# A change to a kernel

A Trainium2 kernel in raw Bass. Each change is traced through the code before it is run; then its result is given, and at the end why.

## The inputs

From the reference program:

~~~python
kernel_name = 'mk_pixart_resid_d4_seqx_r8_5deb8b'
~~~

The reference program's inputs, by name, type and shape:

~~~text
x: float32 [4, 512, 128]
ctx_1024: float32 [4, 77, 128]
condB_tau: float32 [4]
fside_BxS2_0: float32 [4, 77]
condB_pt: float32 [4]
_lenS2: int32 [4]
L0_xcond_Wq: float32 [128, 128]
L0_xcond_bq: float32 [128]
L0_xcond_Wk: float32 [128, 128]
L0_xcond_bk: float32 [128]
L0_xcond_Wv: float32 [128, 128]
L0_xcond_bv: float32 [128]
L0_xcond_Wo: float32 [128, 128]
L0_xcond_bo: float32 [128]
L0_ffn_router_w: float32 [128, 16]
L0_ffn_router_b: float32 [16]
L0_ffn_w1: float32 [16, 128, 256]
L0_ffn_b1: float32 [16, 256]
L0_ffn_w2: float32 [16, 256, 128]
L0_ffn_b2: float32 [16, 128]
L1_xcond_Wq: float32 [128, 128]
L1_xcond_bq: float32 [128]
L1_xcond_Wk: float32 [128, 128]
L1_xcond_bk: float32 [128]
L1_xcond_Wv: float32 [128, 128]
L1_xcond_bv: float32 [128]
L1_xcond_Wo: float32 [128, 128]
L1_xcond_bo: float32 [128]
L1_ffn_Wr: float32 [128, 8]
L1_ffn_br: float32 [8]
L1_ffn_W1: float32 [8, 128, 256]
L1_ffn_b1: float32 [8, 256]
L1_ffn_W2: float32 [8, 256, 128]
L1_ffn_b2: float32 [8, 128]
L2_xcond_W_a: float32 [128, 128]
L2_xcond_W_c: float32 [128, 256]
L2_ffn_in_proj_w: float32 [384, 128]
L2_ffn_in_proj_b: float32 [384]
L2_ffn_out_w: float32 [128, 128]
L2_ffn_out_b: float32 [128]
L2_ffn_ln1_g: float32 [128]
L2_ffn_ln1_b: float32 [128]
L2_ffn_router_w: float32 [8, 128]
L2_ffn_router_b: float32 [8]
L2_ffn_w1: float32 [8, 128, 128]
L2_ffn_b1: float32 [8, 128]
L2_ffn_w2: float32 [8, 128, 128]
L2_ffn_b2: float32 [8, 128]
L2_ffn_ln2_g: float32 [128]
L2_ffn_ln2_b: float32 [128]
L3_xcond_Wq: float32 [128, 128]
L3_xcond_bq: float32 [128]
L3_xcond_Wk: float32 [128, 128]
L3_xcond_bk: float32 [128]
L3_xcond_Wv: float32 [128, 128]
L3_xcond_bv: float32 [128]
L3_xcond_Wo: float32 [128, 128]
L3_xcond_bo: float32 [128]
L3_ffn_gate_w: float32 [16, 128]
L3_ffn_gate_bias: float32 [16]
L3_ffn_w1: float32 [16, 64, 128]
L3_ffn_w2: float32 [16, 128, 64]
L3_ffn_w3: float32 [16, 64, 128]
L3_ffn_ws1: float32 [64, 128]
L3_ffn_ws2: float32 [128, 64]
L3_ffn_ws3: float32 [64, 128]
~~~

## The kernel

This version passes the check below. Parts that the changes do not touch are left out, as marked.

~~~python
from contextlib import ExitStack
import numpy as np
import concourse.bass as bass
from concourse import mybir
from concourse.alu_op_type import AluOpType as ALU
F32 = mybir.dt.float32
BF16 = mybir.dt.bfloat16
U32 = mybir.dt.uint32
I32 = mybir.dt.int32
ACT = mybir.ActivationFunctionType
AX = mybir.AxisListType
P = 128
NB = 4
SQ = 512
TPB = SQ // P
NT = NB * TPB
SK = 77
CK = NB * SK
NH = 16
DK = P // NH
NG = 4
HPG = NH // NG
PAIRS = NH // 2
# ... lines 24 to 27 left out
ATTN, MOE, LOCAL, MHA, GLU = "attn", "moe", "local", "mha", "glu"
LAYERS = [ATTN, MOE, ATTN, MOE, LOCAL, MHA, ATTN, GLU]
NL = len(LAYERS)
ATTN_NO = {0: 0, 2: 1, 6: 2}
EXPERTS = {1: 16, 3: 8, 5: 8, 7: 16}
HIDDEN_CHUNKS = {1: 2, 3: 2, 5: 1}
GLU_PAIRS = 9
# ... lines 35 to 43 left out
for _name, _n in (("ident", 128), ("head_mask", HPG), ("low_rows", 1), ("high_rows", 1), ("pick_head", NH),
# ... lines 45 to 55 left out
ACC = ("acc0", "acc1")
BANK = {"wide0": 0, "wide1": 2, "small0": 4, "small1": 5, "acc0": 6, "acc1": 7}
def num_row(h):
    return 32 * (h % 4) + 8 * ((h // 4) % 2) + 16 * (h // 8)
class Slots:
    def __init__(self, made, read):
        self.made, self.read = made, read
# ... lines 63 to 72 left out
    def before(self, job):
        slot, n = self.where[job]
        return (self.read[slot], n - 1) if n > 1 else None
    def is_made(self, job):
        slot, n = self.where[job]
        return self.made[slot], n
    def is_read(self, job):
        slot, n = self.where[job]
        return self.read[slot], n
    def bank(self, job):
        return BANK[self.where[job][0]]
def build(nc, A, out):
    with ExitStack() as ctx:
# ... lines 86 to 89 left out
        PS = ctx.enter_context(nc.psum_tensor("psum_all", [P, 8, 512], F32))
        X = sb("x_resid", [P, NT, P])
        XN = sb("x_normed", [P, NT, P])
        XT = sb("x_turned", [P, NB, SQ])
# ... lines 94 to 117 left out
        LCTX = w2[3][:, :, :, :].rearrange("p e c d -> p (e c d)").rearrange("p (t j d) -> p t j d", t=NB, j=TPB)
# ... lines 119 to 125 left out
        att = sb("att", [P, 6, SQ])
        spare = att[:, :, :].rearrange("p a b -> p (a b)")
        kf, kr = spare[:, 0:CK], spare[:, CK:2 * CK]
        kparts = spare[:, 2 * CK:2 * CK + 3 * CK // 2].bitcast(BF16).rearrange("p (j s) -> p j s", j=3)
        KB = spare[:, 1078:1078 + 3 * HPG * CK // 2].bitcast(BF16).rearrange("p (j h s) -> p j h s", j=3, h=HPG)
# ... lines 131 to 135 left out
        V2 = sb("v2", [SK, NB, NH, 32])
        tscale = sb("tscale", [P, NB])
        QS = 3
# ... lines 139 to 146 left out
        ES = 3
        HS = 3
        hT = sb("hT", [P, HS, 2, SQ])
        Eexp = hT[0:SK, :, :, :]
# ... lines 151 to 154 left out
        LS = (T2[:, 0:2, :, :].rearrange("p a b c -> p (a b c)").bitcast(F32)[:, 0:NB * TPB * SK]
# ... lines 156 to 174 left out
        def const(name, n=P):
            a, b = CONSTS[name]
            return consts[0:n, a:b]
# ... lines 178 to 183 left out
        slots = Slots({s: sem(f"made_{s}") for s in BANK}, {s: sem(f"read_{s}") for s in BANK})
# ... lines 185 to 206 left out
        s_prod = sem("att_out_ready")
# ... lines 208 to 217 left out
        s_lp = sem("local_probs_ready")
        s_p5 = sem("qk_products_ready")
        s_s5 = sem("mha_shifted_ready")
        s_e5 = sem("mha_exps_ready")
        s_c5 = sem("mha_ctx_ready")
        s_h5 = sem("h_ready")
        s_pin = sem("qkv_ready")
        s_actc = sem("act_chain")
        s_dve = [sem(f"dve_chain{i}") for i in range(NL + 1)]
        s_pv = sem("values_summed")
        s_yglu = sem("glu_summed")
        units = [(L, b) for L in range(NL) for b in range(NB)]
        attn_units = [(L, b) for L, b in units if LAYERS[L] == ATTN]
        n_attn = {u: i for i, u in enumerate(attn_units)}
        moe_units = [(L, b) for L, b in units if LAYERS[L] in (MOE, MHA, GLU)]
        n_moe = {u: i for i, u in enumerate(moe_units)}
        exp_units = [u for u in moe_units if LAYERS[u[0]] == MOE]
        n_exp = {u: i for i, u in enumerate(exp_units)}
        def steps_of(L):
            return PAIRS if LAYERS[L] == ATTN else GLU_PAIRS if LAYERS[L] == GLU else EXPERTS[L]
        def following(u):
            L, b = u
            if b < NB - 1:
                return (L, b + 1)
            return (L + 1, 0) if L + 1 < NL and LAYERS[L + 1] not in (LOCAL, MHA) else None
        def after_next(u):
# ... lines 244 to 262 stand in the diff
        for L, b in units:
            if LAYERS[L] == LOCAL:
                if b == 0:
                    norms += [("in", L, c) for c in range(NB)]
# ... lines 267 to 283 stand in the diff
                eng.wait_ge(s_yglu, (GLU_PAIRS - 1) * b + p + 1)
            else:
                eng.wait_ge(*slots.is_made(("Y", 7, b)))
        block = ctx.enter_context(nc.Block())
        @block.tensor
        def _(pe):
            def start(job, kind):
                slots.take(job, kind)
                w = slots.before(job)
                if w:
                    pe.wait_ge(*w)
                return slots.bank(job)
            def finish(job, ins):
                ins.then_inc(slots.is_made(job)[0], 1)
            def have(job):
                pe.wait_ge(*slots.is_read(job))
            def turn(job, src, ready, value):
                pe.wait_ge(ready, value)
                k = start(job, SMALL)
                for i in range(TPB):
                    mm = pe.transpose(PS[:, k, 128 * i:128 * i + 128], src[:, i, :], ident)
                finish(job, mm)
            def front(L, b):
                turn(("T", L, b), XN[:, TPB * b:TPB * b + TPB, :], s_xn, n_in[L, b])
            def k_prep(a):
                pe.wait_ge(s_w["a"], 16 * 2)
                pe.wait_ge(s_c, 16 * 8)
                k = start(("K", a), SMALL)
                finish(("K", a), pe.matmul(PS[:, k, 0:CK], wattn[:, a, 1, :], ctxT[:, :], start=True, stop=True))
                k = start(("V", a), SMALL)
                for b in range(NB):
                    mm = pe.matmul(PS[0:SK, k, 128 * b:128 * b + 128], ctxT[:, SK * b:SK * b + SK],
                                   wattn[:, a, 2, :], start=True, stop=True)
                finish(("V", a), mm)
            def project_q(L, b):
                have(("T", L, b))
                k = start(("Q", L, b), SMALL)
                finish(("Q", L, b), pe.matmul(PS[:, k, :], wattn[:, ATTN_NO[L], 0, :], XT[:, b, :],
                                              start=True, stop=True))
            def max_scores(L, b, i):
                u = n_attn[L, b]
# ... lines 325 to 330 left out
                for g in range(NG):
                    k = start(("M", L, b, i, g), SMALL)
                    o = PS[:, k, 0:HPG * SK].rearrange("p (h s) -> p h s", h=HPG)
                    finish(("M", L, b, i, g),
                           pe.matmul(o, T1[:, u % QS, g, 128 * i:128 * i + 128],
                                     KS1[:, HPG * g:HPG * g + HPG, SK * b:SK * b + SK], start=True, stop=True))
            def turn_max(L, b):
                u = n_attn[L, b]
                pe.wait_ge(s_nmx, u + 1)
                k = start(("MT", L, b), SMALL)
                for i in range(TPB):
                    mm = pe.transpose(PS[0:2 * NH, k, 128 * i:128 * i + 128], nmx2[:, u % 2, i, :], ident)
                finish(("MT", L, b), mm)
            def attn_unit(L, b, hook):
                u = n_attn[L, b]
                def scores(p):
                    k = start(("S", L, b, p), WIDE)
                    for y in range(2):
                        h = 2 * p + y
                        keys = slice(SK * b, SK * b + SK)
                        pe.matmul(PS[0:SK, k + y, :], KS1[:, h, keys], T1[:, u % QS, h // HPG, :],
                                  start=True, stop=False)
                        mm = pe.matmul(PS[0:SK, k + y, :], KS2[:, h, keys], T2[:, u % QS, h // HPG, :],
                                       start=False, stop=True)
                    finish(("S", L, b, p), mm)
                have(("MT", L, b))
                pe.wait_ge(s_t2[u], 16 * 12)
                pe.wait_ge(s_v2, ATTN_NO[L] + 1)
# ... lines 359 to 376 stand in the diff
            def attn_out(L, b):
                pe.wait_ge(s_prod, n_attn[L, b] + 1)
                k = start(("O", L, b), SMALL)
                for i in range(TPB):
                    mm = pe.matmul(PS[:, k, 128 * i:128 * i + 128], att[:, 5, 128 * i:128 * i + 128],
                                   wattn[:, ATTN_NO[L], 3, :], start=True, stop=True)
                finish(("O", L, b), mm)
            def route(L, b):
                have(("T2" if LAYERS[L] == MHA else "T", L, b))
                k = start(("R", L, b), SMALL)
                for i in range(TPB):
                    mm = pe.matmul(PS[:, k, 16 * i:16 * i + EXPERTS[L]], XT[:, b, 128 * i:128 * i + 128], rw[L],
                                   start=True, stop=True)
                finish(("R", L, b), mm)
            def turn_combine(L, b):
                n = n_moe[L, b]
                pe.wait_ge(s_cw, n + 1)
                k = start(("CT", L, b), SMALL)
                for i in range(TPB):
                    if LAYERS[L] == GLU:
                        mm = pe.transpose(PS[0:64, k, 128 * i:128 * i + 128], c7[:, b % 2, i, :], ident)
                    else:
                        mm = pe.transpose(PS[0:EXPERTS[L], k, 128 * i:128 * i + 128],
                                          C[:, TPB * b + i, 0:EXPERTS[L]], ident)
                finish(("CT", L, b), mm)
            def moe_unit(L, b, hook):
                E, NC = EXPERTS[L], HIDDEN_CHUNKS[L]
                pe.wait_ge(s_w[f"m{L}"], 16 * 3)
                def hidden(e):
                    k = start(("H", L, b, e), WIDE)
                    for c in range(NC):
                        mm = pe.matmul(PS[:, k + c, :], w1[L][:, e, 128 * c:128 * c + 128], XT[:, b, :],
                                       start=True, stop=True)
                    finish(("H", L, b, e), mm)
                hidden(0)
                have(("CT", L, b))
                k = start(("B2", L, b), ACC)
                for i in range(TPB):
                    mm = pe.matmul(PS[:, k, 128 * i:128 * i + 128], cT[0:E, b % 2, 128 * i:128 * i + 128],
                                   b2[L][:, :], start=True, stop=True)
                finish(("B2", L, b), mm)
                for e in range(E):
                    if e + 1 < E:
                        hidden(e + 1)
                    k = start(("Y", L, b, e), ACC)
                    have(("H", L, b, e))
                    hs = (E * b + e) % HS
                    for i in range(TPB):
                        for c in range(NC):
                            mm = pe.matmul(PS[:, k, 128 * i:128 * i + 128],
                                           hT[:, hs, c, 128 * i:128 * i + 128],
                                           w2[L][:, e, c, :], start=(c == 0), stop=(c == NC - 1))
                    finish(("Y", L, b, e), mm)
                    hook(e)
            def glu_unit(L, b, hook):
                pe.wait_ge(s_w["m7"], 16 * 3)
                pe.wait_ge(s_ones, 3)
                def hidden(p):
                    k = start(("H", L, b, p), WIDE)
                    pe.matmul(PS[:, k, :], w1[7][:, p, :], XT[:, b, :], start=True, stop=True)
                    finish(("H", L, b, p),
                           pe.matmul(PS[:, k + 1, :], w3_7[:, p, :], XT[:, b, :], start=True, stop=True))
                    k = start(("CB", L, b, p), SMALL)
                    finish(("CB", L, b, p), pe.matmul(PS[:, k, :], pick7[:, 128 * p:128 * p + 128],
                                                      cT7[:, b % 2, :], start=True, stop=True))
                have(("CT", L, b))
                hidden(0)
                for p in range(GLU_PAIRS):
                    if p + 1 < GLU_PAIRS:
                        hidden(p + 1)
                    if p == 0:
                        k = start(("Y", L, b), ACC)
                    have(("CB", L, b, p))
                    for i in range(TPB):
                        mm = pe.matmul(PS[:, k, 128 * i:128 * i + 128], gl[:, (GLU_PAIRS * b + p) % 3, 1, 128 * i:128 * i + 128],
                                       w2[7][:, p, :], start=(p == 0 and i == 0), stop=(p == GLU_PAIRS - 1),
                                       skip_group_check=True)
                    if p == GLU_PAIRS - 1:
                        finish(("Y", L, b), mm)
                    else:
                        mm.then_inc(s_yglu, 1)
                    hook(p)
            def local_layer(L):
                for b in range(NB):
                    front(L, b)
                pe.wait_ge(s_w["loc"], 16)
                k = start(("E4",), SMALL)
                finish(("E4",), pe.matmul(PS[:, k, 0:CK], wloc[:, 0, :], ctxT[:, :], start=True, stop=True))
                for b in range(NB):
                    have(("T", L, b))
                    have(("E4",))
                    k = start(("LS", b), SMALL)
                    for i in range(TPB):
                        mm = pe.matmul(PS[:, k, SK * i:SK * i + SK], XT[:, b, 128 * i:128 * i + 128],
                                       Eloc[:, SK * b:SK * b + SK], start=True, stop=True)
                    finish(("LS", b), mm)
                for b in range(NB):
                    pe.wait_ge(s_lp, b + 1)
                    k = start(("LT", b), SMALL)
                    for i in range(TPB):
                        mm = pe.transpose(PS[0:SK, k, 128 * i:128 * i + 128], LS[:, b, i, :], ident)
                    finish(("LT", b), mm)
                pe.wait_ge(s_gc, 1)
                for b in range(NB):
                    have(("LT", b))
                    k = start(("LC", b), SMALL)
                    finish(("LC", b), pe.matmul(PS[:, k, :], Gc[:, b, :], LPT[0:SK, b, :],
                                                start=True, stop=True))
                for b in range(NB):
                    have(("LC", b))
                    k = start(("LO", b), SMALL)
                    for i in range(TPB):
# ... lines 489 to 491 left out
                        mm = pe.matmul(o, XT[:, b, 128 * i:128 * i + 128], wloc[:, 2, :], start=False, stop=True)
                    finish(("LO", b), mm)
            def mha_layer(L):
                for b in range(NB):
                    front(L, b)
                pe.wait_ge(s_w["m5"], 16 * 3)
                for b in range(NB):
                    have(("T", L, b))
                    for i in range(TPB):
                        k = start(("QKV", b, i), SMALL)
                        finish(("QKV", b, i), pe.matmul(PS[:, k, 0:3 * P], XT[:, b, 128 * i:128 * i + 128],
                                                        win5[:, 0:3 * P], start=True, stop=True))
                pe.wait_ge(s_c5, TPB)
                for b in range(NB):
                    k = start(("AT", b), SMALL)
                    for i in range(TPB):
                        mm = pe.transpose(PS[:, k, 128 * i:128 * i + 128], LCTX[:, b, i, :], ident)
                    finish(("AT", b), mm)
                    have(("AT", b))
                    k = start(("AO", b), SMALL)
                    for i in range(TPB):
                        mm = pe.matmul(PS[:, k, 128 * i:128 * i + 128],
                                       hT[:, b % HS, b // HS, 128 * i:128 * i + 128],
                                       win5[:, 3 * P:4 * P], start=True, stop=True)
                    finish(("AO", b), mm)
                mha_front(L, 0)
                route(L, 0)
                turn_combine(L, 0)
            def mha_front(L, b):
                turn(("T2", L, b), H5[:, TPB * b:TPB * b + TPB, :], s_h5, b + 1)
            def stage_of(stage, L, b):
                if stage == "front":
                    (mha_front if LAYERS[L] == MHA else front)(L, b)
                elif stage == "Q":
                    project_q(L, b)
                elif stage == "MT":
                    turn_max(L, b)
                elif stage == "R":
                    route(L, b)
                elif stage == "CT":
                    turn_combine(L, b)
                else:
                    max_scores(L, b, int(stage[1]))
            k_prep(0)
            for x in BEFORE:
                stage_of(*x)
            for n, (L, b) in enumerate(units):
                if LAYERS[L] == LOCAL:
                    if b == 0:
                        local_layer(L)
# ... lines 542 to 554 stand in the diff
                    if step == 3 and (L, b) == (3, 1):
                        k_prep(2)
                {ATTN: attn_unit, MOE: moe_unit, MHA: moe_unit, GLU: glu_unit}[LAYERS[L]](L, b, hook)
        @block.vector
        def _(dve):
            count = [0] * (NL + 1)
            stage = [0]
            def link(ins):
                j = stage[0]
                count[j] += 1
                ins.then_inc(s_dve[j], 1)
                dve.wait_ge(s_dve[j], count[j])
            def made(job):
                dve.wait_ge(*slots.is_made(job))
                return slots.bank(job)
            def read(job, ins):
                ins.then_inc(slots.is_read(job)[0], 1)
            def settled(job):
                dve.wait_ge(*slots.is_read(job))
            def norm(which, L, b, src, dst, post=None):
                n = norms.index((which, L, b))
                if n >= 1:
                    dve.wait_ge(s_stat, n)
                for i in range(TPB):
                    ins = dve.bn_stats(stats[:, i, :], src[:, i, :])
                link(ins)
# ... lines 581 to 585 left out
                for i in range(TPB):
                    ins = dve.tensor_scalar(dst[:, i, :], src[:, i, :], mv[:, n % 2, i, 0:1], rstd[:, n % 2, i:i + 1],
                                            ALU.subtract, ALU.mult)
# ... lines 589 to 594 left out
            def front(L, b):
# ... lines 596 to 598 left out
            def delta_parts():
                link(dve.tensor_scalar(drow[:, 1, :], drow[:, 0, :], ATT_SCALE, None, ALU.mult))
# ... lines 601 to 604 left out
            def k_prep(a):
                k = made(("K", a))
                read(("K", a), dve.tensor_scalar(kf[:, :], PS[:, k, 0:CK], col(f"bk{a}"), None, ALU.add))
                settled(("K", a))
# ... lines 609 to 614 left out
                mask = const("head_mask")
                for j in range(3):
                    for h in range(HPG):
                        ins = dve.tensor_scalar(KB[:, j, h, :], kparts[:, j, :], mask[:, h:h + 1], None, ALU.mult)
                ins.then_inc(s_kb, 1)
                k = made(("V", a))
# ... lines 621 to 623 left out
                for half in range(2):
                    for sub in range(2):
                        hs = slice(8 * half + 4 * sub, 8 * half + 4 * sub + 4)
                        c0 = 16 * half + 8 * sub
                        for b in range(NB):
                            ins = dve.tensor_tensor(V2[:, b, hs, c0:c0 + DK], v[:, b, hs, :], bias[:, hs, :], ALU.add)
                read(("V", a), ins)
                settled(("V", a))
                dve.engine_nop().then_inc(s_v2, 1)
            def split_q(L, b):
                u = n_attn[L, b]
                k = made(("Q", L, b))
                if u:
                    dve.wait_ge(s_q3, u)
                read(("Q", L, b), dve.tensor_scalar(qf[:, :], PS[:, k, :], col(f"bq{ATTN_NO[L]}"), tscale[:, b:b + 1],
                                                    ALU.add, ALU.mult))
                settled(("Q", L, b))
                if u:
                    dve.wait_ge(s_t1[u - 1], 16 * 12)
                    dve.wait_ge(s_t2[u - 1], 16 * 12)
                q = qparts
                link(dve.tensor_copy(q[:, 0, :], qf[:, :]))
                link(dve.tensor_tensor(qr[:, :], qf[:, :], q[:, 0, :], ALU.subtract))
                link(dve.tensor_copy(q[:, 1, :], qr[:, :]))
                dve.tensor_tensor(q[:, 2, :], qr[:, :], q[:, 1, :], ALU.subtract).then_inc(s_q3, 1)
            def max_scores(L, b, i):
                u = n_attn[L, b]
                if u >= 1 and i == 0:
                    dve.wait_ge(s_nmx, u)
                for g in range(NG):
                    job = ("M", L, b, i, g)
                    k = made(job)
                    read(job, dve.tensor_reduce(nmx[:, u % 2, i, HPG * g:HPG * g + HPG],
                                                PS[:, k, 0:HPG * SK].rearrange("p (h s) -> p h s", h=HPG),
                                                AX.X, ALU.max, negate=True))
            def max_parts(L, b):
                u = n_attn[L, b]
                settled(("M", L, b, TPB - 1, NG - 2))
                settled(("M", L, b, TPB - 1, NG - 1))
                m = nmx[:, u % 2, :, :]
                link(dve.tensor_copy(nmxh[:, :, :], m))
                dve.tensor_copy(nmx2[:, u % 2, :, 0:NH], nmxh[:, :, :])
                dve.tensor_tensor(nmx2[:, u % 2, :, NH:2 * NH], m, nmxh[:, :, :], ALU.subtract).then_inc(s_nmx, 1)
# ... lines 667 to 677 stand in the diff
            def divide_heads(L, b):
                u = n_attn[L, b]
                settled(("PV", L, b, 1))
                dve.wait_ge(s_R, u + 1)
                link(dve.stream_shuffle(att[:, 0, :], att[:, 4, :], [(i + 16) % 32 for i in range(32)]))
                dve.tensor_tensor(att[:, 5, :], att[:, 3, :], att[:, 0, :], ALU.mult).then_inc(s_prod, 1)
            def add_out(L, b):
                k = made(("O", L, b))
                dve.wait_ge(s_bo, n_attn[L, b] + 1)
                x = tiles(X, b)
                read(("O", L, b), dve.tensor_tensor(x, PS[:, k, :].rearrange("p (i d) -> p i d", i=TPB), x, ALU.add))
                settled(("O", L, b))
            def spread(ap, n):
                return ap.unsqueeze(len(ap.shape)).to_broadcast(list(ap.shape) + [n])
            def over(ap, n):
                return ap.unsqueeze(1).to_broadcast([ap.shape[0], n] + list(ap.shape[1:]))
            def top(values, n=16):
                for i in range(TPB):
                    ins = dve.max(v8[:, i, :], values[:, i, 0:n])
                link(ins)
                for i in range(TPB):
                    ins = dve.max_index(i8[:, i, :], v8[:, i, :], values[:, i, 0:n])
                link(ins)
                link(dve.tensor_copy(if8[:, :, :], i8[:, :, :]))
            def chosen(dst, K, n):
                io = const("iota16")[:, 0:n]
                for i in range(TPB):
                    ins = dve.tensor_tensor(oh[:, i, 0:K, 0:n], over(io, K), spread(if8[:, i, 0:K], n), ALU.is_equal)
# ... lines 706 to 709 left out
            def logits_of(L, b):
                k = made(("R", L, b))
                E = EXPERTS[L]
                z = PS[:, k, 0:16 * TPB].rearrange("p (i e) -> p i e", i=TPB)[:, :, 0:E]
                read(("R", L, b), dve.tensor_tensor(lg[:, :, 0:E], z, over(row(f"rb{L}"), TPB), ALU.add))
                settled(("R", L, b))
                return lg[:, :, 0:E]
            def route_moe(L, b):
                E = EXPERTS[L]
# ... lines 719 to 731 left out
                link(dve.tensor_tensor(em, ex, mask, ALU.mult))
                link(dve.tensor_reduce(r1[:, 0, :], em if L == 1 else ex, AX.X, ALU.add))
                link(dve.reciprocal(r1[:, 1, :], r1[:, 0, :]))
                dve.tensor_tensor(tiles(C, b)[:, :, 0:E], em, spread(r1[:, 1, :], E), ALU.mult).then_inc(s_cw, 1)
                dve.wait_ge(s_cw, n + 1)
            def route_mha(L, b):
                E = EXPERTS[L]
# ... lines 739 to 742 left out
                dve.tensor_tensor(tiles(C, b)[:, :, 0:E], over(const("iota16")[:, 0:E], TPB), spread(r1[:, 2, :], E),
                                  ALU.is_equal).then_inc(s_cw, 1)
                dve.wait_ge(s_cw, n + 1)
            def route_glu(L, b):
                n = n_moe[L, b]
                dve.wait_ge(s_cw, n)
                dve.wait_ge(*slots.is_read(("R", L, b)))
# ... lines 750 to 756 left out
                link(dve.tensor_scalar(kb, kg, BIG, BIG, ALU.mult, ALU.subtract))
                sm = r16[:, 3, :, :]
                for i in range(TPB):
                    ins = dve.tensor_tensor(sm[:, i, :].rearrange("p (g e) -> p g e", g=4),
                                            s[:, i, :].rearrange("p (g e) -> p g e", g=4), spread(kg[:, i, :], 4), ALU.mult)
                link(ins)
                for i in range(TPB):
                    v = sm[:, i, :].rearrange("p (g e) -> p g e", g=4)
                    ins = dve.tensor_tensor(v, v, spread(kb[:, i, :], 4), ALU.add)
# ... lines 766 to 770 left out
                link(dve.tensor_tensor(c, sig, mask, ALU.mult))
# ... lines 772 to 779 left out
            def moe_unit(L, b, hook):
                dst = H5 if L == 5 else X
                E = EXPERTS[L]
                k = made(("B2", L, b))
                d = tiles(dst, b)
                read(("B2", L, b), dve.tensor_tensor(d, PS[:, k, :].rearrange("p (i d) -> p i d", i=TPB), d, ALU.add))
                last = ("B2", L, b)
                for e in range(E):
                    k = made(("Y", L, b, e))
                    settled(last)
                    for i in range(TPB):
                        t = TPB * b + i
                        ins = dve.scalar_tensor_tensor(dst[:, t, :], PS[:, k, 128 * i:128 * i + 128],
                                                       C[:, t, e:e + 1], dst[:, t, :], ALU.mult, ALU.add)
                    last = ("Y", L, b, e)
                    read(last, ins)
                    hook(e)
                settled(last)
                if L == 5:
# ... lines 799 to 801 left out
                    link(dve.tensor_tensor(y, y, g, ALU.mult))
                    link(dve.tensor_tensor(y, y, s, ALU.add))
                    link(dve.tensor_tensor(tiles(X, b), tiles(X, b), y, ALU.add))
            def glu_unit(L, b, hook):
                for p in range(GLU_PAIRS):
# ... lines 807 to 809 left out
                    k = made(("H", L, b, p))
                    read(("H", L, b, p), dve.tensor_tensor(gl[:, x, 0, :], PS[:, k + 1, :], gl[:, x, 0, :], ALU.mult))
                    settled(("H", L, b, p))
                    k = made(("CB", L, b, p))
                    if n >= 3:
                        glu_summed(dve, n - 3)
                    read(("CB", L, b, p), dve.tensor_tensor(gl[:, x, 1, :], PS[:, k, :], gl[:, x, 0, :], ALU.mult))
                    hook(p)
                k = made(("Y", L, b))
                x = tiles(X, b)
                read(("Y", L, b), dve.tensor_tensor(x, PS[:, k, :].rearrange("p (i d) -> p i d", i=TPB), x, ALU.add))
            def window_prep():
# ... lines 822 to 828 left out
                io = const("iota77")
# ... lines 830 to 832 left out
                for b in range(NB):
                    ins = dve.scalar_tensor_tensor(keep[:, b, :], io, en[:, b:b + 1], negm[:, b, :], ALU.is_le, ALU.mult)
                link(ins)
                link(dve.tensor_scalar(negm[:, :, :], keep[:, :, :], MASKED, MASKED, ALU.mult, ALU.subtract))
                link(dve.tensor_scalar(gau[:, 0, :], row("pt", SK), const("iota_col", SK), None, ALU.subtract))
                dve.tensor_tensor(gau[:, 1, :], gau[:, 0, :], gau[:, 0, :], ALU.mult).then_inc(s_lg, 1)
            def local_layer(L):
                dve.wait_ge(s_ge, 1)
                for b in range(NB):
                    ins = dve.tensor_scalar(Gc[:, b, :], ctxN[:, b, :], gau[:, 2, b:b + 1], None, ALU.mult)
                ins.then_inc(s_gc, 1)
                for b in range(NB):
                    front(L, b)
                for b in range(NB):
                    k = made(("LS", b))
                    s = LS[:, b, :, :]
                    read(("LS", b), dve.tensor_tensor(s, PS[:, k, 0:TPB * SK].rearrange("p (i s) -> p i s", i=TPB),
                                                      over(keep[:, b, :], TPB), ALU.mult))
                    settled(("LS", b))
# ... lines 852 to 854 left out
                for b in range(NB):
# ... lines 856 to 859 left out
                    dve.tensor_tensor(s, s, spread(r1[:, 2, :], SK), ALU.mult).then_inc(s_lp, 1)
                for b in range(NB):
                    dve.wait_ge(*slots.is_read(("LO", b)))
                    x = tiles(X, b)
                    link(dve.tensor_tensor(x, tiles(XN, b), x, ALU.add))
            def mha_layer(L):
                for b in range(NB):
                    front(L, b)
                for b in range(NB):
                    for i in range(TPB):
                        k = made(("QKV", b, i))
                        read(("QKV", b, i), dve.tensor_tensor(QKV[:, b, i, :], PS[:, k, 0:3 * P], row("in_b"), ALU.add))
                settled(("QKV", NB - 1, TPB - 1))
                settled(("QKV", NB - 1, TPB - 2))
                dve.engine_nop().then_inc(s_pin, 1)
                for j in range(TPB):
# ... lines 876 to 881 left out
                    for t in range(NB):
                        ins = dve.tensor_tensor(sc4[:, t, :, :], sc4[:, t, :, :], over(mx[:, t, :], NB), ALU.subtract)
# ... lines 884 to 889 left out
                    for t in range(NB):
                        ins = dve.tensor_tensor(sc4[:, t, :, :], sc4[:, t, :, :], over(rs[:, t, :], NB), ALU.mult)
                    link(ins)
                    pv = PV5.rearrange("p (t s c) -> p t s c", t=NB, s=NB)
                    for t in range(NB):
                        for s in range(NB):
                            ins = dve.tensor_tensor(pv[:, t, s, :].rearrange("p (h d) -> p h d", h=NH),
                                                    spread(sc4[:, t, s, :], DK),
                                                    QKV[:, s, j, 2 * P:3 * P].rearrange("p (h d) -> p h d", h=NH), ALU.mult)
# ... lines 899 to 903 left out
                for b in range(NB):
                    k = made(("AO", b))
                    h = tiles(H5, b)
                    read(("AO", b), dve.tensor_tensor(h, PS[:, k, :].rearrange("p (i d) -> p i d", i=TPB), tiles(XN, b), ALU.add))
                    settled(("AO", b))
                    link(dve.tensor_tensor(h, h, over(row("out_b"), TPB), ALU.add))
                    norm("ln1", L, b, h, h)
                    link(dve.tensor_tensor(h, h, over(row("ln1_g"), TPB), ALU.mult))
# ... lines 912 to 914 left out
            def stage_of(stage, L, b):
                if stage == "front":
                    if LAYERS[L] != MHA:
                        front(L, b)
                elif stage == "Q":
                    split_q(L, b)
                elif stage == "MT":
                    max_parts(L, b)
                elif stage == "R":
                    {MOE: route_moe, MHA: route_mha, GLU: route_glu}[LAYERS[L]](L, b)
                elif stage != "CT":
                    max_scores(L, b, int(stage[1]))
            stage[0] = NL
            dve.wait_ge(s_c, 16 * 8)
            dve.memset(KS1[96:128, :, :], 0.0).then_inc(s_ones, 1)
            dve.tensor_copy(KS2[96:128, :, :], spread(const("pick_head")[96:128, :], CK)).then_inc(s_ones, 1)
            dve.tensor_copy(pick7[:, :], XN[0:64, 0:GLU_PAIRS, :].rearrange("p a b -> p (a b)")).then_inc(s_ones, 1)
            link(dve.tensor_scalar(tscale[:, :], row("tau"), ATT_SCALE, None, ALU.mult))
            delta_parts()
            link(dve.memset(g8[:, :, :], -3e38))
            k_prep(0)
            link(dve.memset(c7[:, :, :, 48:64], 0.0))
            link(dve.memset(c7[:, :, :, 48:49], 1.0))
            for x in BEFORE:
                stage_of(*x)
            for n, (L, b) in enumerate(units):
                stage[0] = L
                if LAYERS[L] == LOCAL:
                    if b == 0:
                        local_layer(L)
# ... lines 945 to 951 stand in the diff
                def hook(step):
# ... lines 953 to 961 stand in the diff
                    if step == 3 and (L, b) == (3, 1):
                        k_prep(2)
                    if step == 3 and (L, b) == (3, 2):
                        window_prep()
                if LAYERS[L] == ATTN:
                    for p in range(PAIRS):
                        hook(p)
                else:
                    {MOE: moe_unit, MHA: moe_unit, GLU: glu_unit}[LAYERS[L]](L, b, hook)
        @block.scalar
        def _(act):
            chain = [0]
            def made(job):
                act.wait_ge(*slots.is_made(job))
                return slots.bank(job)
            def read(job, ins):
                ins.then_inc(slots.is_read(job)[0], 1)
            def move(job, dst, src):
                k = made(job)
                read(job, nc.scalar.copy(dst, src(k)))
            def front(L, b):
                move(("T", L, b), XT[:, b, :], lambda k: PS[:, k, :])
            def place_max(L, b):
                u = n_attn[L, b]
                move(("MT", L, b), T2[96:128, u % QS, :, :],
                     lambda k: PS[0:2 * NH, k, :].unsqueeze(1).to_broadcast([2 * NH, NG, SQ]))
            def attn_unit(L, b, hook):
                u = n_attn[L, b]
                for p in range(PAIRS):
                    k = made(("S", L, b, p))
                    if PAIRS * u + p >= ES:
# ... lines 993 to 998 stand in the diff
                chain[0] += 1
                nc.scalar.activation(att[:, 4, :], att[:, 2, :], ACT.Ln).then_inc(s_actc, 1)
                act.wait_ge(s_actc, chain[0])
                nc.scalar.activation(att[:, 4, :], att[:, 4, :], ACT.Exp, scale=-1.0).then_inc(s_R, 1)
            def route(L, b):
                E = EXPERTS[L]
                if LAYERS[L] == GLU:
                    act.wait_ge(s_cw, n_moe[L, b])
                    k = made(("R", L, b))
                    read(("R", L, b), nc.scalar.activation(r16[:, 0, :, :], PS[:, k, 0:16 * TPB].rearrange("p (i e) -> p i e", i=TPB),
                                                           ACT.Sigmoid))
                elif LAYERS[L] == MOE:
                    act.wait_ge(s_lr, n_exp[L, b] + 1)
                    nc.scalar.activation(r16[:, 2, :, 0:E], r16[:, 0, :, 0:E], ACT.Exp).then_inc(s_le, 1)
            def turn_combine(L, b):
                if LAYERS[L] == GLU:
                    move(("CT", L, b), cT7[:, b % 2, :], lambda k: PS[0:64, k, :])
                else:
                    move(("CT", L, b), cT[0:EXPERTS[L], b % 2, :], lambda k: PS[0:EXPERTS[L], k, :])
            def moe_unit(L, b, hook):
                E, NC = EXPERTS[L], HIDDEN_CHUNKS[L]
                for e in range(E):
                    k = made(("H", L, b, e))
                    n = E * b + e
                    if n >= HS:
                        act.wait_ge(*slots.is_made(("Y", L, (n - HS) // E, (n - HS) % E)))
# ... lines 1025 to 1027 left out
                    read(("H", L, b, e), ins)
                    hook(e)
            def glu_unit(L, b, hook):
                for p in range(GLU_PAIRS):
                    n = GLU_PAIRS * b + p
                    k = made(("H", L, b, p))
                    if n >= 3:
                        m = n - 3
                        act.wait_ge(*slots.is_read(("CB", L, m // GLU_PAIRS, m % GLU_PAIRS)))
                    nc.scalar.activation(gl[:, n % 3, 0, :], PS[:, k, :], ACT.Silu).then_inc(s_sil, 1)
                    hook(p)
            def local_layer(L):
                act.wait_ge(s_lg, 1)
                nc.scalar.activation(gau[:, 2, :], gau[:, 1, :], ACT.Exp, scale=-1.0 / DEV_POW).then_inc(s_ge, 1)
                for b in range(NB):
                    front(L, b)
# ... lines 1044 to 1051 left out
                for b in range(NB):
                    k = made(("LO", b))
                    read(("LO", b), nc.scalar.activation(XN[:, TPB * b:TPB * b + TPB, :],
                                                         PS[:, k, :].rearrange("p (i d) -> p i d", i=TPB), ACT.Tanh))
            def mha_layer(L):
                for b in range(NB):
                    front(L, b)
                for j in range(TPB):
                    act.wait_ge(s_s5, j + 1)
                    sc = m5[:, j % 2, 0, :]
                    nc.scalar.activation(sc, sc, ACT.Exp, scale=ATT_SCALE).then_inc(s_e5, 1)
                for b in range(NB):
                    move(("AT", b), hT[:, b % HS, b // HS, :], lambda k: PS[:, k, :])
                move(("T2", L, 0), XT[:, 0, :], lambda k: PS[:, k, :])
                turn_combine(L, 0)
            def stage_of(stage, L, b):
                if stage == "front":
                    move(("T2" if LAYERS[L] == MHA else "T", L, b), XT[:, b, :], lambda k: PS[:, k, :])
                elif stage == "MT":
                    place_max(L, b)
                elif stage == "R":
                    route(L, b)
                elif stage == "CT":
                    turn_combine(L, b)
            for x in BEFORE:
                stage_of(*x)
            for n, (L, b) in enumerate(units):
                if b == 0 and L:
                    if LAYERS[L - 1] == ATTN:
                        values_summed(act, PAIRS * n_attn[L - 1, NB - 1] + PAIRS - 1)
                    elif LAYERS[L - 1] in (MOE, MHA):
                        act.wait_ge(*slots.is_made(("Y", L - 1, NB - 1, EXPERTS[L - 1] - 1)))
                if LAYERS[L] == LOCAL:
                    if b == 0:
                        local_layer(L)
# ... lines 1087 to 1093 stand in the diff
                        if at == step:
# ... lines 1095 to 1100 stand in the diff
            pool.memset(mhalf[:, :], -0.5).then_inc(s_pool0, 1)
            pool.memset(V2[:, :, :, :], 0.0).then_inc(s_pool0, 1)
            pool.wait_ge(s_pool0, 2)
            for half in range(2):
                for sub in range(2):
                    h0, c0 = 8 * half + 4 * sub, 16 - 16 * half + 8 * sub
                    for b in range(NB):
                        ins = pool.memset(V2[:, b, h0:h0 + 4, c0:c0 + DK], 1.0)
            ins.then_inc(s_pool0, 1)
            pool.memset(T1[96:128, :, :, :], 1.0).then_inc(s_pool0, 1)
            pool.wait_ge(s_pool0, 4)
            pool.wait_ge(s_c, 16 * 8)
            for n, (which, L, b) in enumerate(norms):
                if (which, L, b) == ("ln1", 5, 0):
                    pool.wait_ge(s_pin, 1)
                    for j in range(TPB):
                        if j:
                            pool.wait_ge(s_s5, j)
                        prod = PROD.rearrange("p (t s c) -> p t s c", t=NB, s=NB)
                        for t in range(NB):
                            ins = pool.tensor_tensor(prod[:, t, :, :],
                                                     QKV[:, t, j, 0:P].unsqueeze(1).to_broadcast([P, NB, P]),
                                                     QKV[:, :, j, P:2 * P], ALU.mult)
                        ins.then_inc(s_p5, 1)
                pool.wait_ge(s_stat, n + 1)
                pool.tensor_scalar(vare[:, n % 2, :], mv[:, n % 2, :, 1], EPS, None, ALU.add).then_inc(s_vare, 1)
                pool.wait_ge(s_vare, n + 1)
                pool.tensor_tensor(rstd[:, n % 2, :], vare[:, n % 2, :], mhalf[:, :], ALU.pow).then_inc(s_rstd, 1)
                if which == "in" and LAYERS[L] == ATTN:
# ... lines 1130 to 1134 left out
        def _(sp):
# ... lines 1136 to 1149 left out
            def place_k(a):
                sp.wait_ge(s_kb, a + 1)
                for q, (K, part) in enumerate(((KS1, 0), (KS1, 0), (KS1, 0), (KS2, 1), (KS2, 1), (KS2, 2))):
                    for g in range(NG):
                        sp.dma_start(K[32 * (q % 3):32 * (q % 3) + 32, HPG * g:HPG * g + HPG, :],
# ... lines 1155 to 1190 left out
            for b in range(NB):
                sp.wait_ge(*slots.is_read(("Y", 7, b)))
                sp.dma_start(od[:, TPB * b:TPB * b + TPB, :], X[:, TPB * b:TPB * b + TPB, :]).then_inc(s_out, 16)
            sp.wait_ge(s_out, 16 * NB)
def constants():
# ... lines 1196 to 1201 left out
    put("head_mask", (r[:, None] % 32) // DK == np.arange(HPG)[None])
    put("low_rows", (r % 32 < 16)[:, None])
    put("high_rows", (r % 32 >= 16)[:, None])
# ... lines 1205 to 1209 left out
    for p in range(GLU_PAIRS - 1):
        for half in range(2):
            for part in range(3):
                pick[16 * part + 2 * p + half, p, 64 * half:64 * half + 64] = 1
# ... lines 1214 to 1228 left out
    for L in (0, 1, 3):
# ... lines 1230 to 1234 left out
    for L, n, k1, k2, kb in ((1, 0, "w1", "w2", "b2"), (3, 1, "W1", "W2", "b2")):
# ... lines 1236 to 1271 left out
~~~

## The check

Each version is built for the chip and then run in the instruction-level simulator with its race detector on. The run must end, and the outputs must be finite and agree with the reference within bounds. A version can fail by a data race, a semaphore race, a deadlock, NaN or inf, wrong values, a read of memory that it has not written, or a refusal by the build. The simulator fills memory that was never written with NaN and refuses most reads of bytes that still belong to an earlier tile.

## Change 1, to the kernel above

~~~diff
--- before.py
+++ after.py
@@ -244,19 +244,23 @@
             L, b = u
             v = (L, b + 2) if b + 2 < NB else (L + 1, b + 2 - NB)
             return v if v[0] < NL and LAYERS[v[0]] == ATTN else None
-        def plan(u):
+        PLACES = {
+            "pe": {"front": 1, "Q": 3, "M0": 0, "M1": 1, "M2": 2, "M3": 3, "MT": 5, "R": 3, "CT": 6},
+            "dve": {"front": 0, "Q": 3, "M0": 0, "M1": 1, "M2": 2, "M3": 3, "MT": 3, "R": 3, "CT": 6},
+            "act": {"front": 2, "Q": 3, "M0": 0, "M1": 0, "M2": 0, "M3": 0, "MT": 6, "R": 3, "CT": 7},
+        }
+        def plan(u, engine):
             todo = []
             v = following(u)
-            if v and LAYERS[v[0]] == ATTN:
-                todo += [(at, stage, *v) for at, stage in zip(B_AT, ("M0", "M1", "M2", "M3", "MT"))]
-            elif v:
-                todo += [(at, stage, *v) for at, stage in zip((0, 3, 5), ("front", "R", "CT"))]
+            if v:
+                todo += [(stage, *v) for stage in (("M0", "M1", "M2", "M3", "MT") if LAYERS[v[0]] == ATTN
+                                                   else ("front", "R", "CT"))]
             v = after_next(u)
             if v:
-                todo += [(at, stage, *v) for at, stage in zip(A_AT, ("front", "Q"))]
+                todo += [(stage, *v) for stage in ("front", "Q")]
+            todo = [(PLACES[engine][x[0]], *x) for x in todo]
             todo.sort(key=lambda x: x[0])
             return [(x[0] * steps_of(u[0]) // 8, *x[1:]) for x in todo]
-        B_AT, A_AT = (0, 1, 2, 3, 5), (5, 6)
         BEFORE = [("front", 0, 0), ("Q", 0, 0), ("front", 0, 1), ("Q", 0, 1)] + [
             (stage, 0, 0) for stage in ("M0", "M1", "M2", "M3", "MT")]
         norms = [("in", L, b) for stage, L, b in BEFORE if stage == "front"]
@@ -267,17 +271,17 @@
                 continue
             if LAYERS[L] == MHA and b == 0:
                 norms += [("in", L, c) for c in range(NB)] + [("ln1", L, c) for c in range(NB)]
-            norms += [("in", *v) for _, stage, *v in plan((L, b)) if stage == "front" and LAYERS[v[0]] != MHA]
+            norms += [("in", *v) for _, stage, *v in plan((L, b), "dve") if stage == "front" and LAYERS[v[0]] != MHA]
             if LAYERS[L] == MHA:
                 norms.append(("ln2", L, b))
         n_in = {x[1:]: i + 1 for i, x in enumerate(x for x in norms if x[0] == "in")}
         def values_summed(eng, n):
             u, p = divmod(n, PAIRS)
-            half = PAIRS // 2
-            if p % half == half - 1:
-                eng.wait_ge(*slots.is_made(("PV", *attn_units[u], p // half)))
+            g = p // 2
+            if g % 2:
+                eng.wait_ge(*slots.is_made(("PV", *attn_units[u], g // 2)))
             else:
-                eng.wait_ge(s_pv, (PAIRS - 2) * u + p - p // half + 1)
+                eng.wait_ge(s_pv, 2 * u + g // 2 + 1)
         def glu_summed(eng, n):
             b, p = divmod(n, GLU_PAIRS)
             if p < GLU_PAIRS - 1:
@@ -359,18 +363,20 @@
                 scores(0)
                 scores(1)
                 for p in range(PAIRS):
-                    if p % (PAIRS // 2) == 0:
-                        k = start(("PV", L, b, p // (PAIRS // 2)), ACC)
-                    have(("S", L, b, p))
-                    for y in range(2):
-                        h = 2 * p + y
-                        j, sub = h % 4, (h // 4) % 2
-                        mm = pe.matmul(PS[32 * j:32 * j + 32, k, :], V2[:, b, h, :],
-                                       Eexp[:, (PAIRS * u + p) % ES, y, :], start=(sub == 0), stop=(sub == 1))
-                    if p % (PAIRS // 2) == PAIRS // 2 - 1:
-                        finish(("PV", L, b, p // (PAIRS // 2)), mm)
-                    else:
-                        mm.then_inc(s_pv, 1)
+                    if p % 2:
+                        g = p // 2
+                        if g % 2 == 0:
+                            k = start(("PV", L, b, g // 2), ACC)
+                        have(("S", L, b, p - 1))
+                        have(("S", L, b, p))
+                        for j in range(HPG):
+                            mm = pe.matmul(PS[32 * j:32 * j + 32, k, :], V2[:, b, HPG * g + j, :],
+                                           Eexp[:, (PAIRS * u + p - 1 + j // 2) % ES, j % 2, :],
+                                           start=(g % 2 == 0), stop=(g % 2 == 1))
+                        if g % 2:
+                            finish(("PV", L, b, g // 2), mm)
+                        else:
+                            mm.then_inc(s_pv, 1)
                     if p + 2 < PAIRS:
                         scores(p + 2)
                     hook(p)
@@ -542,13 +548,13 @@
                     continue
                 if LAYERS[L] == MHA and b == 0:
                     mha_layer(L)
-                todo = plan((L, b))
+                todo = plan((L, b), "pe")
                 prev = units[n - 1] if n and LAYERS[units[n - 1][0]] == ATTN else None
                 def hook(step):
                     for at, *x in todo:
                         if at == step:
                             stage_of(*x)
-                    if step == 2 and prev:
+                    if step == 3 and prev:
                         attn_out(*prev)
                     if step == 3 and (L, b) == (1, 2):
                         k_prep(1)
@@ -667,11 +673,8 @@
             def join_heads(L, b):
                 u = n_attn[L, b]
                 low, high = const("low_rows"), const("high_rows")
-                ja, jb = ("PV", L, b, 0), ("PV", L, b, 1)
-                k = made(ja)
-                dve.tensor_scalar(att[:, 0, :], PS[:, k, :], high, None, ALU.mult)
-                read(ja, dve.tensor_scalar(att[:, 1, :], PS[:, k, :], low, None, ALU.mult))
-                settled(ja)
+                jb = ("PV", L, b, 1)
+                settled(("PV", L, b, 0))
                 k = made(jb)
                 dve.scalar_tensor_tensor(att[:, 2, :], PS[:, k, :], low, att[:, 0, :], ALU.mult, ALU.add).then_inc(s_D, 1)
                 read(jb, dve.scalar_tensor_tensor(att[:, 3, :], PS[:, k, :], high, att[:, 1, :], ALU.mult, ALU.add))
@@ -945,7 +948,7 @@
                     continue
                 if LAYERS[L] == MHA and b == 0:
                     mha_layer(L)
-                todo = plan((L, b))
+                todo = plan((L, b), "dve")
                 prev = units[n - 1] if n and LAYERS[units[n - 1][0]] == ATTN else None
                 if prev:
                     join_heads(*prev)
@@ -953,9 +956,9 @@
                     for at, *x in todo:
                         if at == step:
                             stage_of(*x)
-                    if step == 0 and prev:
+                    if step == 1 and prev:
                         divide_heads(*prev)
-                    if step == 2 and prev:
+                    if step == 3 and prev:
                         add_out(*prev)
                     if step == 3 and (L, b) == (1, 2):
                         k_prep(1)
@@ -993,6 +996,13 @@
                         values_summed(act, PAIRS * u + p - ES)
                     read(("S", L, b, p), nc.scalar.activation(Eexp[:, (PAIRS * u + p) % ES, :, :], PS[0:SK, k:k + 2, :], ACT.Exp))
                     hook(p)
+            def part_heads(L, b):
+                u = n_attn[L, b]
+                k = made(("PV", L, b, 0))
+                if u:
+                    act.wait_ge(s_prod, u)
+                nc.scalar.mul(att[:, 0, :], PS[:, k, :], const("high_rows"))
+                read(("PV", L, b, 0), nc.scalar.mul(att[:, 1, :], PS[:, k, :], const("low_rows")))
             def invert_sums(L, b):
                 u = n_attn[L, b]
                 act.wait_ge(s_D, u + 1)
@@ -1087,7 +1097,7 @@
                     continue
                 if LAYERS[L] == MHA and b == 0:
                     mha_layer(L)
-                todo = plan((L, b))
+                todo = plan((L, b), "act")
                 prev = units[n - 1] if n and LAYERS[units[n - 1][0]] == ATTN else None
                 def hook(step):
                     for at, *x in todo:
@@ -1095,6 +1105,8 @@
                             stage_of(*x)
                     if step == 0 and prev:
                         invert_sums(*prev)
+                    if step == 5 and LAYERS[L] == ATTN:
+                        part_heads(L, b)
                 {ATTN: attn_unit, MOE: moe_unit, MHA: moe_unit, GLU: glu_unit}[LAYERS[L]](L, b, hook)
         @block.gpsimd
         def _(pool):
~~~

### Trace

1. The hunks in order.
   - `plan(u, engine)`: a PLACES table replaces B_AT and A_AT, giving each engine its own step per stage.
   - `norms` uses the "dve" plan. `values_summed` counts groups of two pairs on `s_pv`.
   - PE `attn_unit`: PV matmuls run at odd p, four heads at a time, into the acc banks.
   - PE loop: "pe" plan; `attn_out(*prev)` moves from step 2 to 3.
   - `join_heads`: the two masked copies of PV 0 leave DVE.
   - DVE loop: "dve" plan; `divide_heads` 0 to 1, `add_out` 2 to 3.
   - ACT: new `part_heads` writes att rows 0 and 1 and reads PV 0.
   - ACT loop: "act" plan; `part_heads` runs at step 5 of ATTN units.

2. PV indices. For p=1, g=0, the heads are 0..3 and the Eexp slots are (8u + 0 + j//2) % 3: pair 0 for j=0,1 and pair 1 for j=2,3, with y = j%2. For p=7, g=3, the heads are 12..15 from pairs 6 and 7. Start is set on g=0,2 and stop on g=1,3, once per 32-partition quadrant. The old code with sub=(h//4)%2 gave the same groups. `have` is called for both pairs. The values hold.

3. Does `s_pv` count correctly? It rises at g=0 and g=2, twice per unit. `values_summed` for g=0 waits for 2u+1 and for g=2 waits for 2u+2. Odd g waits for PV made. ACT at p=3 needs g0, which PE issues at p=1. At p=5 it needs pair 2 (g1), issued at p=3; at p=7 pair 4 (g2), issued at p=5. PE `scores(5)` at p=3 needs S3 read, and S3 needs only g0. No cycle in this ring.

4. `part_heads`: who orders att rows 0 and 1? For u>0, `act.wait_ge(s_prod, u)` follows `divide_heads` of u-1, the last DVE use of row 0; row 1 was read earlier, in `join_heads`. `join_heads` does `settled(("PV", L, b, 0))` before reading, and the increment sits on the second mul. The Trainium skill states that the ScalarE queue is strict FIFO. For u=0 the `kf`/`kr`/`kparts` bytes are DVE scratch used before `s_kb`, and PV 0 depends on scores from those keys. The mask columns come with `s_c`, which PE awaited before the matmuls that ACT awaits. A [P,1] scale operand is something an ACTIVATE takes, and ScalarE may read PSUM. These accesses close.

5. ATTN unit with an ATTN follower, b = 1: the SMALL jobs on PE are M0 x4, M1 x4, T, M2 x4, M3 x4, Q, O, MT. With two small banks (`"small0": 4, "small1": 5`), a job waits for the job two before it; the body of `take` is left out, but `before` returns the previous reader of the same slot, and alternation is what two slots give. M2 g1 needs T read, which ACT does at step 2 after S2; PE issued S2 at p=0. O needs M3 g3 read, which DVE does before `max_parts`. MT needs Q read, which DVE does before `add_out`. It runs.

6. MoE unit (1,2), 16 steps: PE has both fronts at 2, `k_prep(1)` at 3, and R and Q at 6; ACT has the fronts at 4. K at PE step 3 needs T(1,3) read by ACT at step 4. Does that stall? ACT step 4 needs H4, which `hidden(e + 1)` issues at e=3 before the hook, and Y1, already made. It proceeds. Unit (3,1), 8 steps: order T, R, K, V; V needs R read, which DVE does in `route_moe` at step 3 before its own `k_prep`. That closes too.

7. GLU unit (7,0), 9 steps, with prev = (6,3) an ATTN unit. The places scale as x*9//8: PE front 1, R 3, CT 6; DVE front 0, R 3; ACT front 2, R 3, CT 7. On top come `divide_heads` at DVE step 1, `attn_out` at PE step 3 and `add_out` at DVE step 3. Each `hidden(p)` also takes a SMALL slot for CB p, and `hidden(p + 1)` precedes the hook of p. PE's SMALL order is therefore:
   - before the loop: CB0; p=0: CB1; p=1: CB2, then T(7,1) in the hook;
   - p=2: CB3; p=3: CB4, then in hook 3: R(7,1), O(6,3).
   
   With alternation, T follows CB1's slot, CB3 follows CB2, CB4 follows T, R follows CB3, and O follows CB4.

8. Is CB4 read before O is needed?
   - PE at hook(3): `stage_of` issues R, then `attn_out(*prev)` reaches `start(("O", L, b), SMALL)`. Its wait is on the read count of CB4's slot.
   - DVE reads CB4 in `read(("CB", L, b, p), ...)` at p=4, after hook(3) of p=3 returns.
   - DVE hook(3): `route_glu` for (7,1) runs first. It waits for R read; PE made R (CB3 was read, since PE passed `have(("CB", L, b, 3))`), and ACT's Sigmoid at ACT step 3 reads it. So `route_glu` finishes.
   - DVE then runs `add_out(*prev)`: `k = made(("O", L, b))` waits for O to be made.
   
   PE waits for DVE's read of CB4; DVE waits for PE's O. CB4 has no other reader. `s_prod` is not the obstacle: DVE step 1 supplied it.

9. Would the old placement have met this? The old order had T at step 0, giving CB0, CB1, T, CB2, CB3, O at step 2. O followed CB2, which PE's `have` at p=2 had already seen read. So the cycle arises from O moving behind R at step 3: before, CB2 lay two before O, and now CB4 lies exactly two before O. Changing which of the two banks comes first does not alter this, since the parity is relative.

10. Remaining GLU units (7,1) to (7,3) have no ATTN prev, so no O. Unit (1,0) has prev (0,3), but its SMALL jobs are only T at step 2 and O at step 3, and T is read by ACT at step 4, reachable as in step 6. Only (7,0) mixes CB, R and O.

11. Weighing: the PV regrouping, the semaphore counts and ACT's new att writes close by printed lines. The cycle in (7,0) does not depend on timing: each side waits for an instruction behind the other's wait in program order. It rests on the left-out `take` rotating the two small slots. The forecast is a hang late in the run, in the last layer's first unit, with no earlier fault found.

Verdict before the run: it deadlocks (chance of passing: 6 in 100).

### Result

The version deadlocked.

~~~text
DeadlockException: Deadlock detected!
simulate(): machine quiescent with 46 timeline(s) still parked — deadlock:
  core 0 I-3714: parked on SemWait { wait: SyncWait { sync_type: semaphore, id: 108, ant_name: Some("read_small0"), wait_mode: sem_ge_imm, wait_value: Some(170), wait_reg: None }, receive_overhead_ns: 29 }
  core 0 I-7329: parked on SemWait { wait: SyncWait { sync_type: semaphore, id: 102, ant_name: Some("made_small0"), wait_mode: sem_ge_imm, wait_value: Some(171), wait_reg: None }, receive_overhead_ns: 11 }
  core 0 I-8808: parked on SemWait { wait: SyncWait { sync_type: semaphore, id: 101, ant_name: Some("made_wide1"), wait_mode: sem_ge_imm, wait_value: Some(115), wait_reg: None }, receive_overhead_ns: 4 }
[cut]
~~~

## Trying a fix

Step 8 of the trace found this: I-3714 is PE's start of O(6,3), parked on `read_small0` >= 170, the read of CB4; I-7329 is DVE's `add_out`, parked on `made_small0` 171, that O. The print is cut. A repair must place O before CB4 and free its slot before R(7,1).

~~~diff
--- before.py
+++ after.py
@@ -555,5 +555,5 @@
                         if at == step:
                             stage_of(*x)
-                    if step == 3 and prev:
+                    if step == (2 if LAYERS[L] == GLU else 3) and prev:
                         attn_out(*prev)
                     if step == 3 and (L, b) == (1, 2):
@@ -959,5 +959,5 @@
                     if step == 1 and prev:
                         divide_heads(*prev)
-                    if step == 3 and prev:
+                    if step == (2 if LAYERS[L] == GLU else 3) and prev:
                         add_out(*prev)
                     if step == 3 and (L, b) == (1, 2):
~~~

In (7,0) the small jobs become CB0, CB1, CB2, T, CB3, O, CB4, R. O waits for T, which ACT reads at its step 2; CB4 waits for CB3, and R waits for O, which DVE now reads before `route_glu`. `divide_heads` at step 1 still supplies `s_prod`. Both engines need the edit, or R and O form a new cycle. ATTN and MOE units keep step 3. The remaining risk is a race or another wait in left-out lines, hidden until now in the last layer. Chance of passing: 88 in 100.

The patched version passed the check.

The run confirms that the cycle in (7,0) is gone and that nothing later fails; it was not run on a chip. The patch cures the fault and gives up the move to step 3 in layer 7. "A repair must place O before CB4" is too strong: DVE could wait for O after reading CB4. "R and O form a new cycle" holds for PE's edit alone; with DVE's alone, DVE waits for O before reading CB3.

## Why change 1 failed

The deciding rule is the code's own: each engine's waits stand in program order, and a job in a rotating bank waits until the job before it in that bank has been read. The reader must therefore not wait for the new job ahead of that read. Before the change, O at step 2 followed CB2, which PE's `have` had already seen read. A chip would hang too (not run).

The trace in hindsight. The forecast was right, for the right cause. Steps 7 and 8 decided it. Values 170 and 171 on `small0` settle the open doubt, the rotation in the left-out `take`, on which steps 5 to 9 rested. Step 10 has one false count: "its SMALL jobs are only T at step 2 and O at step 3". Unit (1,0) also issues R at step 6 and CT at step 12 (3 and 6, times 16 // 8). That step also passes over (3,0), whose `prev` is (2,3); there T, R, O come in order, O follows T, and ACT reads T at step 2, so it closes. Step 4 is false for u=4 and u=8 where it calls `divide_heads` of u-1 "the last DVE use of row 0": `k_prep(1)` in unit (1,2) and `k_prep(2)` in unit (3,1) write `kf`, which lies in row 0, after that `s_prod` count is reached. For those writes the order comes through the keys, as the step argues for u=0, and the patched version passed with the same lines. No second fault showed.

To carry over. When a change moves stages between steps in a kernel with rotating PSUM banks, list the bank order per unit type. Then check that the read of each job's predecessor in its bank does not wait, directly or through another engine, for the new job or for anything that PE issues after it.
